# A change to a kernel

A Trainium2 kernel in raw Bass. Each change is traced through the code before it is run; then its result is given, and at the end why.

## The inputs

From the reference program:

~~~python
kernel_name = 'mk_gnn_preln_d1_gnn_r64_02fad3'
_drawn_inputs = setup_inputs
def setup_inputs(seed: int=0):
    np.random.seed(seed)
    _w = jnp.asarray
    def _rec_inputs():
        import jax
        import jax.numpy as jnp
        _gk = jax.random.key(seed)
        x = -0.000929 + 1 * jax.random.normal(jax.random.fold_in(_gk, 1), (100000, 32), jnp.float32)
        src = jax.random.randint(jax.random.fold_in(_gk, 2), (25000,), 0, 100000, jnp.int32)
        dst = jax.random.randint(jax.random.fold_in(_gk, 3), (25000,), 0, 100000, jnp.int32)
        _o = jnp.argsort(dst, stable=True)
        src = src[_o]
        dst = dst[_o]
        edge_attr_4 = 0.00086875 + 0.999764 * jax.random.normal(jax.random.fold_in(_gk, 11), (25000, 4), jnp.float32)
        edge_attr_8 = jax.random.uniform(jax.random.fold_in(_gk, 12), (25000, 8), jnp.float32, 0.0, 1)
        return (x, src, dst, edge_attr_4, edge_attr_8)
    x, src, dst, edge_attr_4, edge_attr_8 = _rec_inputs()
    def _L0_gnn_setup():
        import jax, jax.numpy as jnp
        import numpy as np
        N = 512
        E = 8192
        MUL = 8
        NB = 8
        HR = 64
        NTP = 4 * MUL * MUL
        AVG_NEI = 16.0
        INV_SQRT3 = 1.0 / np.sqrt(3.0)
        ALPHA = 1.0 / np.sqrt(2.0 * MUL)
        key = jax.random.key(seed)
        ks = jax.random.split(key, 12)
        h = jax.random.normal(ks[0], (N, 4 * MUL), jnp.float32)
        edge_index = jax.random.randint(ks[1], (2, E), 0, N)
        edge_sh = jax.random.normal(ks[2], (E, 4), jnp.float32)
        edge_radial = jax.random.uniform(ks[3], (E, NB), jnp.float32)
        def lin(k, fi, fo):
            return (jax.random.normal(k, (fi, fo), jnp.float32) / np.sqrt(fi)).astype(jnp.float32)
        W1 = lin(ks[4], NB, HR)
        b1 = jnp.zeros((HR,), jnp.float32)
        W2 = lin(ks[5], HR, HR)
        b2 = jnp.zeros((HR,), jnp.float32)
        W3 = lin(ks[6], HR, NTP)
        b3 = jnp.zeros((NTP,), jnp.float32)
        Ws = jax.random.normal(ks[7], (MUL, MUL), jnp.float32)
        Wv = jax.random.normal(ks[8], (MUL, MUL), jnp.float32)
        return dict(h=h, edge_index=edge_index, edge_sh=edge_sh, edge_radial=edge_radial, n_atoms=N, W1=W1, b1=b1, W2=W2, b2=b2, W3=W3, b3=b3, Ws=Ws, Wv=Wv)
    _L0_gnn_all = _L0_gnn_setup()
    _L0_gnn_in = {k: v for k, v in _L0_gnn_all.items() if k in ('W1', 'b1', 'W2', 'b2', 'W3', 'b3', 'Ws', 'Wv')}
    del _L0_gnn_all
    return {'x': x, 'src': src, 'dst': dst, 'edge_attr_4': edge_attr_4, 'edge_attr_8': edge_attr_8, 'L0_gnn_W1': _L0_gnn_in['W1'], 'L0_gnn_b1': _L0_gnn_in['b1'], 'L0_gnn_W2': _L0_gnn_in['W2'], 'L0_gnn_b2': _L0_gnn_in['b2'], 'L0_gnn_W3': _L0_gnn_in['W3'], 'L0_gnn_b3': _L0_gnn_in['b3'], 'L0_gnn_Ws': _L0_gnn_in['Ws'], 'L0_gnn_Wv': _L0_gnn_in['Wv']}
def setup_inputs(seed=0):
    import zlib
    import numpy as np
    out = dict(_drawn_inputs(seed))
    spreads = {'L0_gnn_b1': (0.0, 0.8), 'L0_gnn_b2': (0.0, 2.0), 'L0_gnn_b3': (0.0, 2.0)}
    factors = {'edge_attr_4': 3.787,
     'edge_attr_8': 8.0,
     'L0_gnn_W1': 4.731,
     'L0_gnn_W2': 4.337,
     'L0_gnn_W3': 3.972,
     'L0_gnn_Ws': 8.0,
     'L0_gnn_Wv': 6.018}
    for name, (base, spread) in spreads.items():
        noise = np.random.default_rng([zlib.crc32(name.encode()), seed]).standard_normal(out[name].shape)
        drawn = base * np.exp(spread * noise) if base else spread * noise
        out[name] = jnp.asarray(drawn.astype(out[name].dtype))
    for name, factor in factors.items():
        out[name] = (out[name] * factor).astype(out[name].dtype)
    return out
~~~

## The kernel

This version passes the check below. Parts that the changes do not touch are left out, as marked.

~~~python
import numpy as np
import concourse.bass as bass
from concourse import mybir
from contextlib import ExitStack
def gnn_layer(nc, x, src, dst, edge_sh, edge_radial, W1, b1, W2, b2, W3, b3, Ws, Wv, out):
    f32, bf16, i32 = mybir.dt.float32, mybir.dt.bfloat16, mybir.dt.int32
    ALU = mybir.AluOpType
    ACT = mybir.ActivationFunctionType
    X = mybir.AxisListType.X
    ds = bass.ds
    P = 128
    N, D = x.shape
    E = src.shape[0]
    MUL = Ws.shape[0]
    NB, HR = W1.shape
    NTP = W3.shape[1]
    EPS = 1e-5
    SCALE = float(1.0 / np.sqrt(2.0 * MUL) / np.sqrt(16.0))
    INV_SQRT3 = float(1.0 / np.sqrt(3.0))
    SELF = float(1.0 / np.sqrt(MUL))
    R = 16
    FULL = N // (P * R)
    CH = [(c * P * R, P, R) for c in range(FULL)]
# ... lines 24 to 28 left out
    NCH = len(CH)
    XS = 8
    DBODY = 8
    DLOOP = FULL // DBODY
    T = E // P
    TAIL = E - T * P
    UT, BT = 8, 4
    NU = T // UT
    NQ = 2 * NU + 1
    assert T + 1 == NU * UT + BT and TAIL > 0
    EARLY = NU // 2
    assert EARLY * 4 == FULL
    DR = D + 1
    BW = BT * P
    HL = (NU // 2 - 2) // 2
    NS = 4
# ... lines 45 to 50 left out
    with ctx:
        def sb(name, shape, dt=f32):
            return ctx.enter_context(nc.sbuf_tensor(name, shape, dt))
        def sem(name):
            return ctx.enter_context(nc.semaphore(name))
        ident = sb("ident", [P, P])
        center = sb("center", [P, P])
# ... lines 58 to 60 left out
        w1big = sb("w1big", [P, 4, P])
# ... lines 62 to 78 left out
        xin = sb("xin", [P, XS, R * D])
        oc = sb("oc", [P, XS, R * D])
        xTs = sb("xTs", [P, 2, R * D])
        rT = sb("rT", [P, 2, R * D])
        sqT = sb("sqT", [P, 2, R * D])
        nstd = sb("nstd", [P, 2, R])
        nrstd = sb("nrstd", [P, 2, R])
        src_slot = [sb(f"src_slot{i}", [P, UT], i32) for i in range(3)]
        xg = [sb(f"xg{i}", [P, UT * D]) for i in range(3)]
# ... lines 88 to 112 left out
        first = sb("first", [P, BT])
# ... lines 114 to 116 left out
        ps = ctx.enter_context(nc.psum_tensor("ps", [P, 8 * 512], f32))
        def bank(b, n=1):
            return ps[:, b * 512:(b + n) * 512]
        psXT = [bank(0), bank(1)]
        psXC = [bank(2), bank(3)]
        psY = [bank(4), bank(5)]
        psV = [bank(6)[:, 0:R], bank(7)[:, 0:R]]
        psTP = [bank(0, 2), bank(2, 2)]
        psMLP = bank(4)
        psER = bank(5)[:, 0:P]
        psDT = bank(6)
        psSUM = bank(7)[:, 0:BT * DR]
        names = """selfw_zero zeroed w_loaded selfw_loaded selfw_scaled selfw_placed pool_const dve_const b3_split b3_placed
            spare_stored landed dst_pad dst_loaded dst_cast sh_loaded
            xT_ready xT_copied xc_ready rs_done v_ready y_ready std_done rstd_done y_used o_done
            gsum_done gc_done gsq_done gvar_done gstd_done grstd_done h_done
            erT_ready erT_copied l1_ready x1_done l2_ready x2_done
            dot_done coef_done tp_ready prod_done red_done outer_done msg_done
# ... lines 135 to 137 left out
        x_loaded = [sem(f"x_loaded{i}") for i in range(XS)]
# ... lines 139 to 142 left out
        def rows(ap, c, base):
            _, p, r = CH[min(base, NCH - 1)]
            r0 = c * (P * R) if base < FULL else CH[base][0]
            return ap[ds(r0, p * r), :].rearrange("(p r) d -> p (r d)", p=p), p, r * D
        def unit_slot(odd):
            return 1 if odd else 2
        def unit_count(half, odd):
            return half + (EARLY // 2 + 1 if odd else 1)
        block = ctx.enter_context(nc.Block())
        @block.sync
        def _(sp):
            def load_src(u, slot):
                sp.dma_start(src_slot[slot][:, :], src_main[:, ds(u * UT, UT)]).then_inc(src_loaded[slot], 16)
            def load_er(u, slot):
                sp.dma_start(er[slot][:, 0:UT * NB], er_main[:, ds(u * UT * NB, UT * NB)])\
                  .then_inc(er_loaded[slot], 16)
            def load_x(c, base):
                if base >= XS:
                    sp.wait_ge(s["o_done"], c - XS + 1)
                v, p, n = rows(x_v, c, base)
                sp.dma_start(xin[0:p, base % XS, 0:n], v).then_inc(x_loaded[base % XS], 16)
            def store(c, base):
                sp.wait_ge(s["o_done"], c + 1)
                v, p, n = rows(out, c, base)
                sp.dma_start(v, oc[0:p, base % XS, 0:n]).then_inc(stored[base % XS], 16)
            lt = T - NU * UT
            for c in range(2):
# ... lines 170 to 175 left out
            for g in range(4):
                sp.dma_start(wself[g * D:(g + 1) * D, g * D:(g + 1) * D], wself32[:, :]).then_inc(s["selfw_placed"], 16)
            sp.wait_ge(s["zeroed"], 1)
            for k in range(UT):
                sp.wait_ge(s["xT_ready"], k + 1)
                if k < 4:
                    load_x(k + 4, k + 4)
                if k == 0:
                    for h in range(2):
                        sp.dma_start(b3f[:, h * NTP:(h + 1) * NTP], b3.rearrange("(a n) -> a n", a=1)).then_inc(s["w_loaded"], 16)
                        sp.dma_start(w3blk[h * HR:(h + 1) * HR, h * NTP:(h + 1) * NTP], W3).then_inc(s["w_loaded"], 16)
                if k == 1:
                    for h in range(2):
                        sp.dma_start(w2blk[h * HR:(h + 1) * HR, h * HR:(h + 1) * HR], W2).then_inc(s["w_loaded"], 16)
                        sp.dma_start(b1col[h * HR:(h + 1) * HR, :], b1.rearrange("(n a) -> n a", a=1)).then_inc(s["w_loaded"], 16)
                        sp.dma_start(b2col[h * HR:(h + 1) * HR, :], b2.rearrange("(n a) -> n a", a=1)).then_inc(s["w_loaded"], 16)
                if k == 2:
                    sp.dma_start(dst_i[:, 0:T], dst_main).then_inc(s["dst_loaded"], 16)
                    sp.dma_start(sh_all[:, 0:T * 4], sh_main).then_inc(s["sh_loaded"], 16)
                sp.dma_start(w1big[k * NB:(k + 1) * NB, k // 2, (k % 2) * HR:(k % 2 + 1) * HR], W1)\
                  .then_inc(s["w_loaded"], 16)
            load_src(EARLY + 1, 2)
            load_er(0, 0)
            load_er(1, 1)
            sp.dma_start(er[2][:, 0:lt * NB], er_main[:, NU * UT * NB:T * NB]).then_inc(s["erlast_loaded"], 16)
            sp.dma_start(er[2][0:TAIL, lt * NB:(lt + 1) * NB], edge_radial[T * P:E, :]).then_inc(s["erlast_loaded"], 16)
            sp.dma_start(sh_all[0:TAIL, T * 4:T * 4 + 4], edge_sh[T * P:E, :]).then_inc(s["sh_loaded"], 16)
            sp.wait_ge(s["dst_pad"], 1)
            sp.dma_start(dst_i[0:TAIL, T:T + 1], dst[T * P:E].rearrange("(n a) -> n a", a=1)).then_inc(s["dst_loaded"], 16)
            sp.dma_start(out[N:N + BT * P, :].rearrange("(p r) d -> p (r d)", p=P), spare0[:, :]).then_inc(s["spare_stored"], 16)
            def node_pass(i, first):
                for k in range(DBODY):
                    c = i * DBODY + k
# ... lines 209 to 231 left out
            def edge_pass(v, half, odd, tiles):
                for h in range(2):
                    sp.wait_ge(s["erT_ready"], 2 * v + h + 1)
                    load_er(2 * v + 2 + h, h)
                slot = unit_slot(odd)
                if tiles:
                    sp.wait_ge(gathered[slot], unit_count(half, odd) * 16 * UT)
                if tiles == UT:
                    load_src(EARLY + 3 + v, slot)
                elif tiles:
                    sp.dma_start(src_slot[slot][:, 0:lt], src_main[:, NU * UT:T]).then_inc(src_loaded[slot], 16)
                    sp.dma_start(src_slot[slot][0:TAIL, lt:lt + 1], src[T * P:E].rearrange("(n a) -> n a", a=1))\
                      .then_inc(src_loaded[slot], 16)
# ... lines 245 to 254 left out
        def _(pool):
# ... lines 256 to 259 left out
            def gather(t, slot):
                pool.indirect_dma_start(xg[slot][:, t * D:(t + 1) * D], None, x,
                                        bass.IndirectOffsetOnAxis(ap=src_slot[slot][:, t:t + 1], axis=0))\
                    .then_inc(gathered[slot], 16)
            def gather_early(i, first):
                for slot in range(2):
                    pool.wait_ge(src_loaded[slot], 16 * (i + 1))
                    if not first:
                        pool.wait_ge(s["gc_done"], 2 * i + slot - 1)
                        pool.nop(nofuse=True)
                    for t in range(UT):
                        gather(t, slot)
# ... lines 272 to 286 left out
            def scatter(q, k):
                pool.wait_ge(s["idx_done"], q + 1)
                if k != 0:
                    pool.wait_ge(s["scattered"], q * 16 * BT)
                pool.nop(nofuse=True).then_inc(s["landed"], 1)
                for a in range(BT):
                    pool.indirect_dma_start(out, bass.IndirectOffsetOnAxis(ap=idx_i[:, k % NS, a:a + 1], axis=0),
                                            sums[:, k % NS, a * DR:a * DR + D], None, compute_op=ALU.add)\
                        .then_inc(s["scattered"], 16)
            def edge_pass(v, half, odd, first, tiles):
                slot, nodd = unit_slot(1 - odd), 1 - odd
                if tiles:
                    pool.wait_ge(src_loaded[slot], 16 * unit_count(half + odd, nodd) + (16 if tiles < UT else 0))
                    pool.wait_ge(s["gc_done"], EARLY + v + 1)
                    pool.nop(nofuse=True)
                for k in range(4):
                    for t in (2 * k, 2 * k + 1):
                        if t < tiles:
                            gather(t, slot)
                    scatter(4 * v + k, k if first else k + 4)
            for k in range(XS):
                pool.wait_ge(stored[k], 16 * len(range(k, NCH, XS)))
            pool.wait_ge(s["spare_stored"], 16)
            edge_pass(0, 0, 0, True, UT)
# ... lines 311 to 318 left out
        def _(act):
            def copy_xT(c, base):
                _, p, r = CH[base]
                n = r // 4 * P if base >= FULL else R * D
                act.wait_ge(s["xT_ready"], c + 1)
                if base >= 2:
                    act.wait_ge(s["xc_ready"], c - 1)
                act.activation(xTs[:, base % 2, 0:n], psXT[base % 2][:, 0:n], ACT.Copy).then_inc(s["xT_copied"], 1)
            def relu_square(c, base):
                _, p, r = CH[base]
                n = r // 4 * P if base >= FULL else R * D
                act.wait_ge(s["xc_ready"], c + 1)
                if base >= 2:
                    act.wait_ge(s["y_ready"], c - 1)
                act.activation(sqT[:, base % 2, 0:n], psXC[base % 2][:, 0:n], ACT.Square)
                act.activation(rT[:, base % 2, 0:n], psXC[base % 2][:, 0:n], ACT.Relu).then_inc(s["rs_done"], 1)
            def node_std(c, base):
                _, p, r = CH[base]
                act.wait_ge(s["v_ready"], c + 1)
                if base >= 2:
                    act.wait_ge(s["rstd_done"], c - 1)
                act.activation(nstd[0:p, base % 2, 0:r], psV[base % 2][0:p, 0:r], ACT.Sqrt,
                               bias=epscol[0:p, :]).then_inc(s["std_done"], 1)
            def feat_square(n, w=UT * D):
                act.wait_ge(s["gc_done"], n + 1)
                act.activation(gsq[:, 0:w], gc[:, 0:w], ACT.Square).then_inc(s["gsq_done"], 1)
            def feat_std(n, w=UT):
                act.wait_ge(s["gvar_done"], n + 1)
                act.activation(gstd[:, 0:w], gvar[:, 0:w], ACT.Sqrt, bias=epscol[:, :], scale=1.0 / D)\
                   .then_inc(s["gstd_done"], 1)
# ... lines 349 to 351 left out
                with nc.allow_non_contiguous_dma(reason="64 weights"):
                    act.dma_start(wself32[MUL + i:D:3, MUL + i:D:3], Wv).then_inc(s["selfw_loaded"], 16)
            act.wait_ge(s["dve_const"], 1)
            def node_step(c, base, i, feats=True):
                if base < NCH:
                    copy_xT(c, base)
                if 1 <= base <= NCH:
                    relu_square(c - 1, base - 1)
                if 2 <= base <= NCH + 1:
                    node_std(c - 2, base - 2)
                if feats and base % 4 == 1:
                    feat_square(2 * i + base % 8 // 4)
                if feats and base % 4 == 3:
                    feat_std(2 * i + base % 8 // 4)
            for k in range(DBODY):
                node_step(k, k, 0)
                if k == 6:
                    act.wait_ge(s["b3_split"], 1)
                    act.dma_start(b3rows[1:2, :], b3mid[:, :]).then_inc(s["b3_placed"], 16)
                    act.dma_start(b3rows[2:3, :], b3lo[:, :]).then_inc(s["b3_placed"], 16)
# ... lines 372 to 376 left out
            def mlp_in(u, k):
                act.wait_ge(s["erT_ready"], u + 1)
                if k > 0:
                    act.wait_ge(s["l1_ready"], u)
                act.activation(erT[:, :], psER, ACT.Copy).then_inc(s["erT_copied"], 1)
            def mlp_one(u, k, w=4 * P):
                act.wait_ge(s["l1_ready"], u + 1)
                if k > 0:
                    act.wait_ge(s["l2_ready"], u)
                act.activation(x1[:, 0:w], psMLP[:, 0:w], ACT.Silu, bias=b1col[:, :]).then_inc(s["x1_done"], 1)
            def mlp_two(u, k, w=4 * P):
                act.wait_ge(s["l2_ready"], u + 1)
                if k > 1:
                    act.wait_ge(s["tp_ready"], 2 * u - 2)
                act.activation(x2[:, k % 2, 0:w], psMLP[:, 0:w], ACT.Silu, bias=b2col[:, :]).then_inc(s["x2_done"], 1)
            def copy_sums(q, k):
                act.wait_ge(s["sum_ready"], q + 1)
                if k >= NS:
                    act.wait_ge(s["landed"], q - NS + 2)
                act.activation(sums[:, k % NS, :], psSUM, ACT.Copy).then_inc(s["sums_done"], 1)
            def dst_col(q, k):
                if k >= NS:
                    act.wait_ge(s["sq_done"], q - NS + 1)
                act.activation(dcol[:, k % NS, :], dst_f[:, ds(q * BT, BT)], ACT.Copy).then_inc(s["dcol_done"], 1)
            def dst_square(q, k):
                act.wait_ge(s["dT_ready"], q + 1)
# ... lines 403 to 421 left out
                    m = act.activation(e[:, o], dsq[:, o], ACT.Relu, bias=onecol[:, :], scale=-1.0,
                                       accum_out=lcnt[:, k % NS, b:b + 1])
                m.then_inc(s["eq_done"], 1)
            act.wait_ge(s["dst_cast"], 1)
            dst_col(0, 0)
            dst_col(1, 1)
            act.wait_ge(s["w_loaded"], 16 * (2 + 8 + UT))
            mlp_in(0, 0)
            mlp_one(0, 0)
# ... lines 431 to 437 left out
            def edge_pass(v, first, last):
                n = EARLY + 1 + v
                for h in range(2):
                    u, k = 2 * v + h, (h if first else h + 4)
                    q, kq = 2 * u, 2 * k
                    end = last and h == 1
                    if h == 0 and not first:
                        feat_std(n - 1)
                    if not end:
                        mlp_in(u + 2, k + 2)
                    if not (first and h == 0):
                        copy_sums(q - 1, kq - 1)
                    dst_square(q + 1, kq + 1)
                    if not end:
                        mlp_one(u + 2, k + 2, 2 * P if last else 4 * P)
                        dst_col(q + 3, kq + 3)
                    dst_equal(q + 1, kq + 1)
                    if h == 1:
                        feat_square(n, BT * D if last else UT * D)
                    copy_sums(q, kq)
                    dst_square(q + 2, kq + 2)
                    if not end:
                        mlp_two(u + 2, k + 2, 2 * P if last else 4 * P)
                        dst_col(q + 4, kq + 4)
                    dst_equal(q + 2, kq + 2)
# ... lines 463 to 468 left out
            copy_sums(NQ - 1, NQ - 1)
        @block.tensor
        def _(pe):
            def transposes(c, base):
                _, p, r = CH[base]
                pe.wait_ge(x_loaded[base % XS], 16 * ((c - base % XS) // XS + 1) if isinstance(c, int)
                           else loaded_count(c, base))
                if base >= 2:
                    pe.wait_ge(s["xT_copied"], c - 1)
                for g in range(r // 4):
                    m = pe.transpose(psXT[base % 2][:, g * P:g * P + p], xin[0:p, base % XS, g * P:(g + 1) * P],
                                     ident[0:p, 0:p])
                m.then_inc(s["xT_ready"], 1)
            loaded = {}
            def loaded_count(c, base):
                return loaded["i"] * (16 * DBODY // XS) + 16 * ((base - DBODY) // XS + 1)
            def centre(c, base):
                _, p, r = CH[base]
                pe.wait_ge(s["xT_copied"], c + 1)
                if base >= 2:
                    pe.wait_ge(s["rs_done"], c - 1)
                n = r // 4 * P
                pe.matmul(psXC[base % 2][:, 0:n], center[:, :], xTs[:, base % 2, 0:n], start=True, stop=True)\
                  .then_inc(s["xc_ready"], 1)
            def products(c, base):
                _, p, r = CH[base]
                pe.wait_ge(s["rs_done"], c + 1)
                if base >= 2:
                    pe.wait_ge(s["std_done"], c - 1)
                    pe.wait_ge(s["y_used"], c - 1)
                for g in range(r // 4):
                    m = pe.matmul(psV[base % 2][0:p, 4 * g:4 * g + 4], sqT[:, base % 2, g * P:g * P + p], ones_g[:, :],
                                  start=True, stop=True)
                m.then_inc(s["v_ready"], 1)
                for g in range(r // 4):
                    m = pe.matmul(psY[base % 2][0:p, g * P:(g + 1) * P], rT[:, base % 2, g * P:g * P + p], wself[:, :],
                                  start=True, stop=True)
                m.then_inc(s["y_ready"], 1)
            def node_step(c, base):
                if base < NCH:
                    transposes(c, base)
                if 1 <= base <= NCH:
                    centre(c - 1, base - 1)
                if 2 <= base <= NCH + 1:
                    if base == 2:
                        pe.wait_ge(s["selfw_placed"], 64)
                    products(c - 2, base - 2)
            pe.wait_ge(s["pool_const"], 2)
            pe.wait_ge(s["dve_const"], 2)
            for k in range(DBODY):
                node_step(k, k)
            with pe.Fori(1, DLOOP) as i:
                loaded["i"] = i
                for k in range(DBODY):
                    node_step(i * DBODY + k, k + DBODY)
            for c in range(FULL, NCH + 2):
                node_step(c, c)
            def er_turn(u, k, slot, loads):
                if slot < 2:
                    pe.wait_ge(er_loaded[slot], 16 * loads)
                else:
                    pe.wait_ge(s["erlast_loaded"], 32)
                if k > 0:
                    pe.wait_ge(s["erT_copied"], u)
                pe.transpose(psER, er[slot][:, :], ident[:, :]).then_inc(s["erT_ready"], 1)
            def layer1(u, k, pairs=4):
                pe.wait_ge(s["erT_copied"], u + 1)
                if k > 0:
                    pe.wait_ge(s["x2_done"], u)
                for j in range(pairs):
                    m = pe.matmul(psMLP[:, j * P:(j + 1) * P], w1big[:, j, :], erT[:, :], start=True, stop=True)
                m.then_inc(s["l1_ready"], 1)
            def layer2(u, k, pairs=4):
                pe.wait_ge(s["x1_done"], u + 1)
                pe.matmul(psMLP[:, 0:pairs * P], w2blk[:, :], x1[:, 0:pairs * P], start=True, stop=True)\
                  .then_inc(s["l2_ready"], 1)
# ... lines 545 to 554 left out
            def dst_rows(q, k):
                pe.wait_ge(s["dcol_done"], q + 1)
                if k >= 1:
                    pe.wait_ge(s["sq_done"], q)
                for b in range(BT):
                    m = pe.transpose(psDT[:, b * P:(b + 1) * P], dcol[:, k % NS, b:b + 1].to_broadcast([P, P]), ident[:, :])
                m.then_inc(s["dT_ready"], 1)
# ... lines 562 to 583 left out
            def edge_pass(v, first, last):
                for h in range(2):
                    u, k = 2 * v + h, (h if first else h + 4)
                    q, kq = 2 * u, 2 * k
                    end = last and h == 1
                    layer3(q + 1, kq + 1, u)
                    dst_rows(q + 1, kq + 1)
                    if not end:
                        er_turn(u + 2, k + 2, 2 if last else h, v + 2)
                    if not (first and h == 0):
                        sum_batch(q - 1, kq - 1)
                    if not end:
                        layer1(u + 2, k + 2, 2 if last else 4)
                    layer3(q + 2, kq + 2, u + 1)
                    dst_rows(q + 2, kq + 2)
                    sum_batch(q, kq)
                    if not end:
                        layer2(u + 2, k + 2, 2 if last else 4)
# ... lines 602 to 608 left out
        def _(dve):
# ... lines 610 to 630 left out
            dve.wait_ge(s["pool_const"], 2)
            dve.tensor_tensor(center[:, :], center[:, :], ident[:, :], ALU.add).then_inc(s["dve_const"], 1)
            dve.wait_ge(s["selfw_loaded"], 64)
            dve.tensor_scalar(wself32[:, :], wself32[:, :], SELF, None, ALU.mult).then_inc(s["selfw_scaled"], 1)
            def scale_weights():
                dve.wait_ge(s["w_loaded"], 16 * (2 + 8 + UT))
                for w in (w3blk, b3f):
                    v = w[:, :].rearrange("p (h n) -> p h n", h=2)
                    dve.tensor_scalar(v[:, :, 0:MUL * MUL], v[:, :, 0:MUL * MUL], SCALE, None, ALU.mult)
                    dve.tensor_scalar(v[:, :, 2 * MUL * MUL:NTP], v[:, :, 2 * MUL * MUL:NTP], SCALE, None, ALU.mult)
                    m = dve.tensor_scalar(v[:, :, MUL * MUL:2 * MUL * MUL], v[:, :, MUL * MUL:2 * MUL * MUL],
                                          SCALE * INV_SQRT3, None, ALU.mult)
                    m.then_inc(s["b3_scaled"], 1)
                dve.wait_ge(s["b3_scaled"], 2)
                dve.tensor_copy(b3rows[0:1, :], b3f[:, :]).then_inc(s["b3_scaled"], 1)
                dve.wait_ge(s["b3_scaled"], 3)
                dve.tensor_tensor(b3f[:, :], b3f[:, :], b3rows[0:1, :], ALU.subtract).then_inc(s["b3_scaled"], 1)
                dve.wait_ge(s["b3_scaled"], 4)
                dve.tensor_copy(b3mid[:, :], b3f[:, :]).then_inc(s["b3_scaled"], 1)
                dve.wait_ge(s["b3_scaled"], 5)
                dve.tensor_tensor(b3r[:, :], b3f[:, :], b3mid[:, :], ALU.subtract).then_inc(s["b3_scaled"], 1)
                dve.wait_ge(s["b3_scaled"], 6)
                dve.tensor_copy(b3lo[:, :], b3r[:, :]).then_inc(s["b3_split"], 1)
            def node_out(c, base):
                _, p, r = CH[base]
                dve.wait_ge(s["std_done"], c + 1)
                dve.reciprocal(nrstd[0:p, base % 2, 0:r], nstd[0:p, base % 2, 0:r]).then_inc(s["rstd_done"], 1)
                dve.wait_ge(s["y_ready"], c + 1)
                dve.wait_ge(s["rstd_done"], c + 1)
                if base >= XS:
                    dve.wait_ge(stored[base % XS], store_count(c, base))
                o = oc[0:p, base % XS, 0:r * D].rearrange("p (r d) -> p r d", d=D)
                dve.tensor_tensor(o, psY[base % 2][0:p, 0:r * D].rearrange("p (r d) -> p r d", d=D),
                                  nrstd[0:p, base % 2, 0:r].rearrange("p (r a) -> p r a", a=1).to_broadcast([p, r, D]),
                                  ALU.mult).then_inc(s["y_used"], 1)
                dve.wait_ge(s["y_used"], c + 1)
                dve.tensor_tensor(oc[0:p, base % XS, 0:r * D], oc[0:p, base % XS, 0:r * D], xin[0:p, base % XS, 0:r * D],
                                  ALU.add).then_inc(s["o_done"], 1)
            loop = {}
            def store_count(c, base):
                if isinstance(c, int):
                    return 16 * (c // XS)
                return loop["i"] * (16 * DBODY // XS) + 16 * ((base - DBODY) // XS)
            def gathered_rows(slot, w):
                return xg[slot][:, 0:w * D].rearrange("p (t d) -> p t d", d=D)
            def feat_sum(n, slot, count, w=UT):
                dve.wait_ge(gathered[slot], count)
                dve.tensor_reduce(gsum[:, 0:w], gathered_rows(slot, w), X, ALU.add).then_inc(s["gsum_done"], 1)
            def feat_centre(n, slot, w=UT):
                dve.wait_ge(s["gsum_done"], n + 1)
                dve.scalar_tensor_tensor(out=gc[:, 0:w * D].rearrange("p (t d) -> p t d", d=D),
                                         in0=gsum[:, 0:w].rearrange("p (t a) -> p t a", a=1).to_broadcast([P, w, D]),
                                         scalar=-1.0 / D, in1=gathered_rows(slot, w), op0=ALU.mult, op1=ALU.add)\
                   .then_inc(s["gc_done"], 1)
            def feat_var(n, w=UT):
                dve.wait_ge(s["gsq_done"], n + 1)
                dve.tensor_reduce(gvar[:, 0:w], gsq[:, 0:w * D].rearrange("p (t d) -> p t d", d=D), X, ALU.add)\
                   .then_inc(s["gvar_done"], 1)
            def feat_rstd(n, w=UT):
                dve.wait_ge(s["gstd_done"], n + 1)
                dve.reciprocal(grstd[:, 0:w], gstd[:, 0:w]).then_inc(s["grstd_done"], 1)
            def feat_scale(n, w=UT):
                dve.wait_ge(s["grstd_done"], n + 1)
                dve.scalar_tensor_tensor(out=h_all[:, ds(n * (UT * D), w * D)].rearrange("p (t d) -> p t d", d=D),
                                         in0=gc[:, 0:w * D].rearrange("p (t d) -> p t d", d=D), scalar=0.0,
                                         in1=grstd[:, 0:w].rearrange("p (t a) -> p t a", a=1).to_broadcast([P, w, D]),
                                         op0=ALU.max, op1=ALU.mult).then_inc(s["h_done"], 1)
            def node_step(c, base, i, feats=True):
                if 2 <= base <= NCH + 1:
                    node_out(c - 2, base - 2)
                if feats:
                    n, slot = 2 * i + base % 8 // 4, base % 8 // 4
                    if base % 4 == 0:
                        feat_sum(n, slot, (i + 1) * (16 * UT))
                        feat_centre(n, slot)
                    if base % 4 == 2:
                        feat_var(n)
                    if base % 4 == 3:
                        feat_rstd(n)
                        feat_scale(n)
            for k in range(DBODY):
                node_step(k, k, 0)
                if k == 4:
                    scale_weights()
            dve.wait_ge(s["pool_const"], 4)
            dve.tensor_copy(trash[:, :], trash_i[:, :])
# ... lines 717 to 730 left out
                    node_step(i * DBODY + k, k + DBODY, i)
            for c in range(FULL, NCH + 2):
                node_step(c, c, DLOOP)
            def coefs(u, k, w=UT):
                t0 = u * UT
                hs = h_all[:, ds(t0 * D, w * D)].rearrange("p (t d) -> p t d", d=D)[:, :, 0:MUL]
                hv = h_all[:, ds(t0 * D, w * D)].rearrange("p (t d) -> p t d", d=D)[:, :, MUL:D]
                sh = sh_all[:, ds(t0 * 4, w * 4)].rearrange("p (t k) -> p t k", k=4)
                c = coef[:, k % 2, 0:w, :]
                dp = dotp[:, 0:w * 24].rearrange("p (t u i) -> p t u i", u=MUL, i=3)
                dve.tensor_tensor(dp, hv.rearrange("p t (u i) -> p t u i", i=3),
                                  sh[:, :, 1:4].rearrange("p t (a i) -> p t a i", a=1).to_broadcast([P, w, MUL, 3]),
                                  ALU.mult)
                m = dve.tensor_tensor(c[:, :, 0:MUL], hs, sh[:, :, 0:1].to_broadcast([P, w, MUL]), ALU.mult)
                m.then_inc(s["dot_done"], 1)
                dve.tensor_tensor(c[:, :, 3 * MUL:6 * MUL].rearrange("p t (i u) -> p t i u", i=3),
                                  hv.rearrange("p t (u i) -> p t i u", i=3),
                                  sh[:, :, 0:1].rearrange("p t (a i) -> p t a i", a=1).to_broadcast([P, w, 3, MUL]),
                                  ALU.mult)
                dve.tensor_copy(c[:, :, 2 * MUL:3 * MUL], hs)
                dve.wait_ge(s["dot_done"], u + 1)
                dve.tensor_reduce(c[:, :, MUL:2 * MUL], dp, X, ALU.add).then_inc(s["coef_done"], 1)
            def index_rank(q, k):
                dve.wait_ge(s["sums_done"], q + 1)
                rank = sums[:, k % NS, :].rearrange("p (t d) -> p t d", d=DR)[:, :, D]
                dve.scalar_tensor_tensor(out=first[:, :], in0=rank, scalar=rank_max[:, :], in1=dmt_all[:, ds(q * BT, BT)],
                                         op0=ALU.is_lt, op1=ALU.mult).then_inc(s["first_done"], 1)
            def index_later(q, k):
                dve.wait_ge(s["eq_done"], q + 1)
                dve.wait_ge(s["first_done"], q + 1)
                dve.scalar_tensor_tensor(out=idx_f[:, :], in0=lcnt[:, k % NS, :], scalar=0.5, in1=first[:, :],
                                         op0=ALU.is_lt, op1=ALU.mult).then_inc(s["idxf_done"], 1)
            def index_out(q, k):
                dve.wait_ge(s["idxf_done"], q + 1)
                dve.tensor_tensor(idx_i[:, k % NS, :], idx_f[:, :], trash[:, :], ALU.add).then_inc(s["idx_done"], 1)
            def products(q, k, u):
                r = k % 2
                w = psTP[k % 2].rearrange("p (t n) -> p t n", n=NTP)
                c = coef[:, k // 2 % 2, r * BT:(r + 1) * BT, :]
                dve.wait_ge(s["tp_ready"], q + 1)
                dve.wait_ge(s["coef_done"], u + 1)
                dve.tensor_tensor(prod[:, :, 0:192].rearrange("p t (g w) -> p t g w", w=MUL),
                                  w[:, :, 0:192].rearrange("p t (g w) -> p t g w", w=MUL),
                                  c[:, :, 0:24].rearrange("p t (g a) -> p t g a", a=1).to_broadcast([P, BT, 24, MUL]), ALU.mult)
                for i in range(3):
                    m = dve.tensor_tensor(prod[:, :, 192 + 64 * i:256 + 64 * i].rearrange("p t (g w) -> p t g w", w=MUL),
                                          w[:, :, 192:256].rearrange("p t (g w) -> p t g w", w=MUL),
                                          c[:, :, 24 + 8 * i:32 + 8 * i].rearrange("p t (g a) -> p t g a", a=1)
                                          .to_broadcast([P, BT, MUL, MUL]), ALU.mult)
                m.then_inc(s["prod_done"], 1)
            def sum_vectors(q, k):
                dve.wait_ge(s["prod_done"], q + 1)
                dve.tensor_reduce(red[:, :, :, :], prod[:, :, 128:384].rearrange("p t (g u w) -> p t g w u", u=MUL, w=MUL),
                                  X, ALU.add).then_inc(s["red_done"], 1)
            def sum_scalars(q, k):
                if k >= 2:
                    dve.wait_ge(s["sum_ready"], q - 1)
                dve.tensor_reduce(msg[:, k % 2, :, 0:MUL], prod[:, :, 0:128].rearrange("p t (u w) -> p t w u", w=MUL),
                                  X, ALU.add)
            def outer_product(q, k):
                dve.wait_ge(s["red_done"], q + 1)
                sh1 = sh_all[:, ds(q * (BT * 4), BT * 4)].rearrange("p (t k) -> p t k", k=4)[:, :, 1:4]
                dve.tensor_tensor(outer[:, :, :].rearrange("p t (w i) -> p t w i", i=3),
                                  red[:, :, 0, :].rearrange("p t (w a) -> p t w a", a=1).to_broadcast([P, BT, MUL, 3]),
                                  sh1.rearrange("p t (a i) -> p t a i", a=1).to_broadcast([P, BT, MUL, 3]), ALU.mult)\
                   .then_inc(s["outer_done"], 1)
            def vectors(q, k):
                dve.wait_ge(s["outer_done"], q + 1)
                dve.tensor_tensor(msg[:, k % 2, :, MUL:D].rearrange("p t (w i) -> p t w i", i=3),
                                  outer[:, :, :].rearrange("p t (w i) -> p t w i", i=3),
                                  red[:, :, 1:4, :].rearrange("p t i w -> p t w i"), ALU.add).then_inc(s["msg_done"], 1)
            dve.wait_ge(s["sh_loaded"], 32)
            def edge_pass(v, half, odd, first, last):
                n = EARLY + 1 + v
                fw = BT if last else UT
                slot = unit_slot(odd)
                count = unit_count(half, odd) * (16 * UT) - (16 * (UT - BT) if last else 0)
                for h in range(2):
                    u, ku = 2 * v + h, (h if first else h + 4)
                    dve.wait_ge(s["h_done"], n - 1 + h)
                    coefs(u, ku)
                    for r in range(2):
                        q, k = 2 * u + r, 2 * ku + r
                        ready = not (first and h == 0)
                        products(q, k, u)
                        if h == 1 and r == 0:
                            feat_sum(n, slot, count, fw)
                        if ready:
                            index_rank(q - 2, k - 2)
                        sum_vectors(q, k)
                        if h == 1 and r == 0:
                            feat_centre(n, slot, fw)
                        if ready:
                            index_later(q - 2, k - 2)
                        sum_scalars(q, k)
                        if ready:
                            index_out(q - 2, k - 2)
                        outer_product(q, k)
                        if not first and h == 0 and r == 1:
                            feat_rstd(n - 1)
                        if h == 1 and r == 1:
                            feat_var(n, fw)
                        vectors(q, k)
                        if not first and h == 0 and r == 1:
                            feat_scale(n - 1)
            edge_pass(0, 0, 0, True, False)
            with dve.Fori(0, HL) as i:
# ... lines 838 to 860 left out
_INS = ["x", "src", "dst", "edge_attr_4", "edge_attr_8", "L0_gnn_W1", "L0_gnn_b1", "L0_gnn_W2", "L0_gnn_b2",
        "L0_gnn_W3", "L0_gnn_b3", "L0_gnn_Ws", "L0_gnn_Wv"]
def kernel(**inputs):
# ... lines 864 to 869 left out
    for name in _INS:
        a = _np.ascontiguousarray(inputs[name])
        arrays[f"in_{name}_dram"] = a
        args.append(nc.dram_tensor(f"in_{name}_dram", a.shape, _mybir.dt.from_np(a.dtype), kind="ExternalInput").ap())
    n, d = inputs["x"].shape
    spare = 4 * 128
    args.append(nc.dram_tensor("out_dram", (n + spare, d), _mybir.dt.float32, kind="ExternalOutput").ap())
# ... lines 877 to 880 left out
~~~

## The check

Each version is built for the chip and then run in the instruction-level simulator with its race detector on. The run must end, and the outputs must be finite and agree with the reference within bounds. A version can fail by a data race, a semaphore race, a deadlock, NaN or inf, wrong values, a read of memory that it has not written, or a refusal by the build. The simulator fills memory that was never written with NaN and refuses most reads of bytes that still belong to an earlier tile.

## Change 1, to the kernel above

~~~diff
--- before.py
+++ after.py
@@ -81,6 +81,8 @@
         xTs = sb("xTs", [P, 2, R * D])
         rT = sb("rT", [P, 2, R * D])
         sqT = sb("sqT", [P, 2, R * D])
+        nsum = sb("nsum", [P, 2, R])
+        xc = sb("xc", [P, 2, R * D])
         nstd = sb("nstd", [P, 2, R])
         nrstd = sb("nrstd", [P, 2, R])
         src_slot = [sb(f"src_slot{i}", [P, UT], i32) for i in range(3)]
@@ -120,7 +122,7 @@
         psXT = [bank(0), bank(1)]
         psXC = [bank(2), bank(3)]
         psY = [bank(4), bank(5)]
-        psV = [bank(6)[:, 0:R], bank(7)[:, 0:R]]
+        psV = [bank(6)[:, 0:R], bank(6)[:, R:2 * R]]
         psTP = [bank(0, 2), bank(2, 2)]
         psMLP = bank(4)
         psER = bank(5)[:, 0:P]
@@ -128,7 +130,7 @@
         psSUM = bank(7)[:, 0:BT * DR]
         names = """selfw_zero zeroed w_loaded selfw_loaded selfw_scaled selfw_placed pool_const dve_const b3_split b3_placed
             spare_stored landed dst_pad dst_loaded dst_cast sh_loaded
-            xT_ready xT_copied xc_ready rs_done v_ready y_ready std_done rstd_done y_used o_done
+            xsum_done xc_done xT_ready xT_copied xc_ready rs_done v_ready y_ready std_done rstd_done y_used o_done
             gsum_done gc_done gsq_done gvar_done gstd_done grstd_done h_done
             erT_ready erT_copied l1_ready x1_done l2_ready x2_done
             dot_done coef_done tp_ready prod_done red_done outer_done msg_done
@@ -176,10 +178,9 @@
             for g in range(4):
                 sp.dma_start(wself[g * D:(g + 1) * D, g * D:(g + 1) * D], wself32[:, :]).then_inc(s["selfw_placed"], 16)
             sp.wait_ge(s["zeroed"], 1)
-            for k in range(UT):
+            for k in range(4):
                 sp.wait_ge(s["xT_ready"], k + 1)
-                if k < 4:
-                    load_x(k + 4, k + 4)
+                load_x(k + 4, k + 4)
                 if k == 0:
                     for h in range(2):
                         sp.dma_start(b3f[:, h * NTP:(h + 1) * NTP], b3.rearrange("(a n) -> a n", a=1)).then_inc(s["w_loaded"], 16)
@@ -192,8 +193,9 @@
                 if k == 2:
                     sp.dma_start(dst_i[:, 0:T], dst_main).then_inc(s["dst_loaded"], 16)
                     sp.dma_start(sh_all[:, 0:T * 4], sh_main).then_inc(s["sh_loaded"], 16)
-                sp.dma_start(w1big[k * NB:(k + 1) * NB, k // 2, (k % 2) * HR:(k % 2 + 1) * HR], W1)\
-                  .then_inc(s["w_loaded"], 16)
+                for t in (2 * k, 2 * k + 1):
+                    sp.dma_start(w1big[t * NB:(t + 1) * NB, t // 2, (t % 2) * HR:(t % 2 + 1) * HR], W1)\
+                      .then_inc(s["w_loaded"], 16)
             load_src(EARLY + 1, 2)
             load_er(0, 0)
             load_er(1, 1)
@@ -321,17 +323,24 @@
                 _, p, r = CH[base]
                 n = r // 4 * P if base >= FULL else R * D
                 act.wait_ge(s["xT_ready"], c + 1)
-                if base >= 2:
-                    act.wait_ge(s["xc_ready"], c - 1)
-                act.activation(xTs[:, base % 2, 0:n], psXT[base % 2][:, 0:n], ACT.Copy).then_inc(s["xT_copied"], 1)
+                if base >= 4:
+                    act.wait_ge(s["xc_ready"], c - 3)
+                act.activation(xTs[:, base // 2 % 2, 0:n], psXT[0][:, 0:n], ACT.Copy).then_inc(s["xT_copied"], 2)
             def relu_square(c, base):
                 _, p, r = CH[base]
                 n = r // 4 * P if base >= FULL else R * D
-                act.wait_ge(s["xc_ready"], c + 1)
+                if base % 2 == 0:
+                    act.wait_ge(s["xc_ready"], c + 1)
+                    src_bank = psXC[base // 2 % 2]
+                else:
+                    act.wait_ge(s["xT_ready"], c + 1)
+                    src_bank = psXT[1]
                 if base >= 2:
                     act.wait_ge(s["y_ready"], c - 1)
-                act.activation(sqT[:, base % 2, 0:n], psXC[base % 2][:, 0:n], ACT.Square)
-                act.activation(rT[:, base % 2, 0:n], psXC[base % 2][:, 0:n], ACT.Relu).then_inc(s["rs_done"], 1)
+                q = src_bank[:, 0:n] if p == P else src_bank[:, 0:p]
+                m = n if p == P else p
+                act.activation(sqT[:, base % 2, 0:m], q, ACT.Square)
+                act.activation(rT[:, base % 2, 0:m], q, ACT.Relu).then_inc(s["rs_done"], 1)
             def node_std(c, base):
                 _, p, r = CH[base]
                 act.wait_ge(s["v_ready"], c + 1)
@@ -352,20 +361,20 @@
                 with nc.allow_non_contiguous_dma(reason="64 weights"):
                     act.dma_start(wself32[MUL + i:D:3, MUL + i:D:3], Wv).then_inc(s["selfw_loaded"], 16)
             act.wait_ge(s["dve_const"], 1)
-            def node_step(c, base, i, feats=True):
-                if base < NCH:
+            def node_step(c, base, i):
+                if base < NCH and base % 2 == 0:
                     copy_xT(c, base)
                 if 1 <= base <= NCH:
                     relu_square(c - 1, base - 1)
                 if 2 <= base <= NCH + 1:
                     node_std(c - 2, base - 2)
-                if feats and base % 4 == 1:
-                    feat_square(2 * i + base % 8 // 4)
-                if feats and base % 4 == 3:
-                    feat_std(2 * i + base % 8 // 4)
+                if base >= 4 and base % 4 == 0:
+                    feat_square(2 * i + base % 8 // 4 - 1)
+                if base >= 4 and base % 4 == 1:
+                    feat_std(2 * i + base % 8 // 4 - 1)
             for k in range(DBODY):
                 node_step(k, k, 0)
-                if k == 6:
+                if k == 7:
                     act.wait_ge(s["b3_split"], 1)
                     act.dma_start(b3rows[1:2, :], b3mid[:, :]).then_inc(s["b3_placed"], 16)
                     act.dma_start(b3rows[2:3, :], b3lo[:, :]).then_inc(s["b3_placed"], 16)
@@ -422,6 +431,7 @@
                     m = act.activation(e[:, o], dsq[:, o], ACT.Relu, bias=onecol[:, :], scale=-1.0,
                                        accum_out=lcnt[:, k % NS, b:b + 1])
                 m.then_inc(s["eq_done"], 1)
+            feat_square(EARLY)
             act.wait_ge(s["dst_cast"], 1)
             dst_col(0, 0)
             dst_col(1, 1)
@@ -441,7 +451,7 @@
                     u, k = 2 * v + h, (h if first else h + 4)
                     q, kq = 2 * u, 2 * k
                     end = last and h == 1
-                    if h == 0 and not first:
+                    if h == 0:
                         feat_std(n - 1)
                     if not end:
                         mlp_in(u + 2, k + 2)
@@ -469,32 +479,41 @@
             copy_sums(NQ - 1, NQ - 1)
         @block.tensor
         def _(pe):
+            loop = {}
             def transposes(c, base):
                 _, p, r = CH[base]
-                pe.wait_ge(x_loaded[base % XS], 16 * ((c - base % XS) // XS + 1) if isinstance(c, int)
-                           else loaded_count(c, base))
-                if base >= 2:
-                    pe.wait_ge(s["xT_copied"], c - 1)
+                if base % 2 == 0:
+                    pe.wait_ge(x_loaded[base % XS], loaded_count(c, base))
+                    rows_in = xin[0:p, base % XS, :]
+                    if base >= 2:
+                        pe.wait_ge(s["xT_copied"], c - 1)
+                else:
+                    pe.wait_ge(s["xc_done"], c + 1)
+                    rows_in = xc[0:p, base // 2 % 2, :]
+                    if base >= 2:
+                        pe.wait_ge(s["rs_done"], c - 1)
                 for g in range(r // 4):
-                    m = pe.transpose(psXT[base % 2][:, g * P:g * P + p], xin[0:p, base % XS, g * P:(g + 1) * P],
+                    m = pe.transpose(psXT[base % 2][:, g * P:g * P + p], rows_in[:, g * P:(g + 1) * P],
                                      ident[0:p, 0:p])
                 m.then_inc(s["xT_ready"], 1)
-            loaded = {}
             def loaded_count(c, base):
-                return loaded["i"] * (16 * DBODY // XS) + 16 * ((base - DBODY) // XS + 1)
+                if isinstance(c, int):
+                    return 16 * (c // XS + 1)
+                return loop["i"] * (16 * DBODY // XS) + 16 * ((base - DBODY) // XS + 1)
             def centre(c, base):
                 _, p, r = CH[base]
                 pe.wait_ge(s["xT_copied"], c + 1)
-                if base >= 2:
-                    pe.wait_ge(s["rs_done"], c - 1)
+                if base >= 4:
+                    pe.wait_ge(s["rs_done"], c - 3)
                 n = r // 4 * P
-                pe.matmul(psXC[base % 2][:, 0:n], center[:, :], xTs[:, base % 2, 0:n], start=True, stop=True)\
-                  .then_inc(s["xc_ready"], 1)
+                pe.matmul(psXC[base // 2 % 2][:, 0:n], center[:, :], xTs[:, base // 2 % 2, 0:n], start=True, stop=True)\
+                  .then_inc(s["xc_ready"], 2)
             def products(c, base):
                 _, p, r = CH[base]
                 pe.wait_ge(s["rs_done"], c + 1)
+                if base >= 1:
+                    pe.wait_ge(s["std_done"], c)
                 if base >= 2:
-                    pe.wait_ge(s["std_done"], c - 1)
                     pe.wait_ge(s["y_used"], c - 1)
                 for g in range(r // 4):
                     m = pe.matmul(psV[base % 2][0:p, 4 * g:4 * g + 4], sqT[:, base % 2, g * P:g * P + p], ones_g[:, :],
@@ -507,7 +526,7 @@
             def node_step(c, base):
                 if base < NCH:
                     transposes(c, base)
-                if 1 <= base <= NCH:
+                if 1 <= base <= NCH and base % 2 == 1:
                     centre(c - 1, base - 1)
                 if 2 <= base <= NCH + 1:
                     if base == 2:
@@ -518,7 +537,7 @@
             for k in range(DBODY):
                 node_step(k, k)
             with pe.Fori(1, DLOOP) as i:
-                loaded["i"] = i
+                loop["i"] = i
                 for k in range(DBODY):
                     node_step(i * DBODY + k, k + DBODY)
             for c in range(FULL, NCH + 2):
@@ -651,6 +670,22 @@
                 dve.tensor_tensor(b3r[:, :], b3f[:, :], b3mid[:, :], ALU.subtract).then_inc(s["b3_scaled"], 1)
                 dve.wait_ge(s["b3_scaled"], 6)
                 dve.tensor_copy(b3lo[:, :], b3r[:, :]).then_inc(s["b3_split"], 1)
+            def centre_rows(c, base):
+                _, p, r = CH[base]
+                dve.wait_ge(x_loaded[base % XS], loaded_count(c, base))
+                xr = xin[0:p, base % XS, 0:r * D].rearrange("p (r d) -> p r d", d=D)
+                k = base // 2 % 2
+                dve.tensor_reduce(nsum[0:p, k, 0:r], xr, X, ALU.add).then_inc(s["xsum_done"], 2)
+                if base >= 4:
+                    dve.wait_ge(s["xT_ready"], c - 3)
+                dve.wait_ge(s["xsum_done"], c + 1)
+                dve.scalar_tensor_tensor(out=xc[0:p, k, 0:r * D].rearrange("p (r d) -> p r d", d=D),
+                                         in0=nsum[0:p, k, 0:r].rearrange("p (r a) -> p r a", a=1).to_broadcast([p, r, D]),
+                                         scalar=-1.0 / D, in1=xr, op0=ALU.mult, op1=ALU.add).then_inc(s["xc_done"], 2)
+            def loaded_count(c, base):
+                if isinstance(c, int):
+                    return 16 * (c // XS + 1)
+                return loop["i"] * (16 * DBODY // XS) + 16 * ((base - DBODY) // XS + 1)
             def node_out(c, base):
                 _, p, r = CH[base]
                 dve.wait_ge(s["std_done"], c + 1)
@@ -695,22 +730,23 @@
                                          in0=gc[:, 0:w * D].rearrange("p (t d) -> p t d", d=D), scalar=0.0,
                                          in1=grstd[:, 0:w].rearrange("p (t a) -> p t a", a=1).to_broadcast([P, w, D]),
                                          op0=ALU.max, op1=ALU.mult).then_inc(s["h_done"], 1)
-            def node_step(c, base, i, feats=True):
+            def node_step(c, base, i):
+                if base % 2 == 0 and base + 1 < NCH:
+                    centre_rows(c + 1, base + 1)
                 if 2 <= base <= NCH + 1:
                     node_out(c - 2, base - 2)
-                if feats:
-                    n, slot = 2 * i + base % 8 // 4, base % 8 // 4
-                    if base % 4 == 0:
-                        feat_sum(n, slot, (i + 1) * (16 * UT))
-                        feat_centre(n, slot)
-                    if base % 4 == 2:
-                        feat_var(n)
-                    if base % 4 == 3:
-                        feat_rstd(n)
-                        feat_scale(n)
+                n, slot = 2 * i + base % 8 // 4, base % 8 // 4
+                if base >= 4 and base % 4 == 1:
+                    feat_var(n - 1)
+                if base >= 4 and base % 4 == 3:
+                    feat_rstd(n - 1)
+                    feat_scale(n - 1)
+                if base % 4 == 3:
+                    feat_sum(n, slot, (i + 1) * (16 * UT))
+                    feat_centre(n, slot)
             for k in range(DBODY):
                 node_step(k, k, 0)
-                if k == 4:
+                if k == 6:
                     scale_weights()
             dve.wait_ge(s["pool_const"], 4)
             dve.tensor_copy(trash[:, :], trash_i[:, :])
@@ -731,6 +767,7 @@
                     node_step(i * DBODY + k, k + DBODY, i)
             for c in range(FULL, NCH + 2):
                 node_step(c, c, DLOOP)
+            feat_var(EARLY)
             def coefs(u, k, w=UT):
                 t0 = u * UT
                 hs = h_all[:, ds(t0 * D, w * D)].rearrange("p (t d) -> p t d", d=D)[:, :, 0:MUL]
@@ -826,12 +863,12 @@
                         if ready:
                             index_out(q - 2, k - 2)
                         outer_product(q, k)
-                        if not first and h == 0 and r == 1:
+                        if h == 0 and r == 1:
                             feat_rstd(n - 1)
                         if h == 1 and r == 1:
                             feat_var(n, fw)
                         vectors(q, k)
-                        if not first and h == 0 and r == 1:
+                        if h == 0 and r == 1:
                             feat_scale(n - 1)
             edge_pass(0, 0, 0, True, False)
             with dve.Fori(0, HL) as i:
~~~

### Trace

1. The hunks in order:
   - SBUF gains `nsum` and `xc`.
   - `psV[1]` moves from bank 7 to bank 6, columns 16 to 31.
   - Semaphores `xsum_done` and `xc_done` are added.
   - SP start-up runs 4 trips, with two `w1big` copies per trip.
   - ACT `copy_xT` runs on even chunks only and increments by 2. `relu_square` reads `psXC` for even chunks and `psXT[1]` for odd ones.
   - ACT feature steps move later by part of a unit, and the b3 DMAs move to k == 7. `feat_square(EARLY)` and a first `feat_std` are added.
   - PE odd chunks transpose `xc`, and `centre` runs on even chunks only with increments of 2. `products` waits `std_done` >= c.
   - DVE gains `centre_rows`, the feature steps shift, `scale_weights` moves to k == 6, and `feat_var(EARLY)` and a first rstd/scale are added.

2. Constants: FULL = 100000 // 2048 = 48, DLOOP = 6, T = 195, TAIL = 40, NU = 24, EARLY = 12. The remaining 1696 rows are cut in lines left out. The printed `r // 4 * P` fits 128x12 followed by 40x4, so NCH = 50, but those lines are not visible. Growth is 4096 + 128 bytes per partition, and the full sum cannot be formed.

3. Do two `psV` halves in one bank collide? PE writes bank 6 in `products(c)` while ACT `node_std(c-1)` could be reading it. The Trainium skill page on PSUM makes any such pair in one bank and quadrant an error, disjoint columns included. The new `if base >= 1: pe.wait_ge(s["std_done"], c)` means `node_std(c-1)` has finished. `node_std(c)` itself waits `v_ready` >= c+1. The bank is exclusive. Each matmul has `start=True` and nothing accumulates across calls, so cleared bits do no harm.

4. Counts in steps of 2. After even c, `xT_copied` is c+2. `centre(c)` waits c+1, which the previous even chunk (value c) does not meet. `transposes(c)` for even c waits c-1; chunk c-2 gives c and chunk c-4 gives c-2, so only the right one meets it. `xc_ready` behaves alike: `relu_square` waits c+1, and `copy_xT` waits c-3, met by `centre(c-4)` giving c-2. For odd c, `xsum_done` and `xc_done` reach exactly c+1. Each semaphore has one producing engine issuing in order. The Trainium skill overview says compute semaphores step by 1; whether that bars a step of 2 is not settled there. The increment takes a number, as the DMA ones do, so this stays a small build risk.

5. Slots. `xc`, `nsum`, `xTs` and `psXC` use `base // 2 % 2`, so reuse is at distance 4.
   - `xc`: `dve.wait_ge(s["xT_ready"], c - 3)` means transposes 0 to c-4 are done.
   - `nsum`: the reduce is issued before that wait. Could the c-4 reader still run? DVE step c-2 waited `y_ready` >= c-3 in `node_out(c-4)`, and that chain passes through `xc_done` of c-4. This orders it.
   - `xTs`: `xc_ready` >= c-3.
   - `psXC`: `rs_done` >= c-3, which is `relu_square(c-4)`.
   - `psXT[1]`: odd transposes wait `rs_done` >= c-1, which is `relu_square(c-2)`.
   - `sqT` and `rT` keep `y_ready` >= c-1.

6. `xin` for odd chunks is first read by DVE, after `x_loaded[base % XS]` >= `loaded_count`. For c = 1 this is 16. In loop i = 3, base 9 it is 48+0+16 = 64, the fourth load of slot 1. For c = 49 it is 112, the seventh. The overwrite waits `o_done`, incremented on DVE after `node_out`, later than `centre_rows`. The `nsum` read follows `dve.wait_ge(s["xsum_done"], c + 1)`, so the same-engine read-after-write is fenced. Both SBUF inputs start at partition 0.

7. Can the odd path deadlock? PE step b (odd) needs `xc_done` of b, which is the first thing in DVE step b-1. DVE step b-2 ends with `node_out(b-4)`, needing `products(b-4)` from PE step b-2. ACT step b-1 supplies `rs_done` b-1 from `relu_square(b-2)`, needing only `transposes(b-2)`. `products(b-2)` needs `node_std(b-3)` from ACT step b-1, which needs `products(b-3)` of PE step b-1. Every edge here points to an earlier step, or from DVE or ACT to PE in the same step.

8. Start-up. SP trips wait `xT_ready` 1 to 4. `transposes(3)` needs `centre_rows(3)` in DVE step 2, with no dependence on weights. `w_loaded` receives 4 + 6 + 8 = 18 DMAs, equal to 2 + 8 + UT. `scale_weights` runs after DVE step 6; ACT waits `b3_split` after step 7. DVE step 6 needs `std_done` 5 from ACT step 6, so there is no cycle. `centre_rows(7)` needs load 7, issued after `xT_ready` 4.

9. Features. DVE base 3: sum/centre(0); ACT base 4: square(0); DVE base 5: var(0); ACT base 5: std(0), after `node_std(3)` that DVE `node_out(3)` needs; DVE base 7: rstd/scale(0), then sum/centre(1) on slot 1. With i = 1, base 8 squares 2-1 = 1, and base 11 sums unit 2 on slot 0 with count 256. With i = 5, base 15 sums unit 11. Tail, i = 6: base 48 square(11), base 49 var and std(11), base 51 scale(11) then sum(12) on slot 0 with count 896. `gc` is overwritten only after `feat_scale` of the previous unit, which itself follows `gsq_done`. `gsq`, `gvar` and `gstd` close through the same chain.

10. Unit 12 finishes late. ACT `feat_square(EARLY)` waits `gc_done` 13, DVE `feat_var(EARLY)` waits `gsq_done` 13, ACT `feat_std(12)` opens edge pass 0, and DVE does rstd/scale(12) at h = 0, r = 1. Waits on `h_done` are n-1+h: 12 at h = 0 (units 0 to 11 done) and 13 at h = 1, after that scale. `feat_centre(13)` comes at h = 1, after `gc` is free. The count agrees. Pool waits `gc_done` 13 for slot 1, and DVE supplies it in the node tail.

11. Tail shapes. For 40x4 the transpose writes `psXT[1][:, 0:40]`, `relu_square` takes m = 40, and `products` reads 40 columns. For a narrow chunk with r above 4 this would miss groups, but the cut is left out, and `n = r // 4 * P` being special for the tail argues against r = 16. `base + 1 < NCH` gives `centre_rows(49)` at base 48, and `centre(48)` runs at base 49.

12. Handover of banks. Chunk 49 now leaves `psV` in bank 6, which `dst_rows(0)` writes. It waits `dcol_done` 1, and ACT issues `dst_col(0, 0)` after `node_std(49)`. ACT is strict FIFO, and that copy's completion follows the earlier read. Bank 1's last reader is now `relu_square(49)`, also on ACT before the x2 work. `layer3` is partly left out, so its first wait is not shown. `node_pass` is also partly left out. Feature centring at base 7 instead of 4 delays `gc_done`, and any SP wait tied to it is unseen; no printed line forms a cycle.

13. Weighing: no printed line gives a fault. The riskiest new access is the shared bank 6, closed by `pe.wait_ge(s["std_done"], c)`. Next is the odd transpose from `xc`, closed by `xc_done` >= c+1. What remains is the step of 2, the unseen tail cut and the unseen SP waits. The forecast is a pass.

Verdict before the run: it passes the check (chance of passing: 82 in 100).

### Result

The version passed the check.

## Why change 1 passed

A near version deadlocked:

~~~text
DeadlockException: Deadlock detected!
simulate(): machine quiescent with 18 timeline(s) still parked — deadlock:
  core 0 I-1276: parked on SemWait { wait: SyncWait { sync_type: semaphore, id: 131, ant_name: Some("gvar_done"), wait_mode: sem_ge_imm, wait_value: Some(1), wait_reg: None }, receive_overhead_ns: 8 }
  core 0 I-1937: parked on SemWait { wait: SyncWait { sync_type: semaphore, id: 117, ant_name: Some("xc_done"), wait_mode: sem_ge_imm, wait_value: Some(8), wait_reg: None }, receive_overhead_ns: 12 }
[cut]
~~~

From that version to this one:

~~~diff
--- before.py
+++ after.py
@@ -179,8 +179,7 @@
                 sp.dma_start(wself[g * D:(g + 1) * D, g * D:(g + 1) * D], wself32[:, :]).then_inc(s["selfw_placed"], 16)
             sp.wait_ge(s["zeroed"], 1)
-            for k in range(UT):
+            for k in range(4):
                 sp.wait_ge(s["xT_ready"], k + 1)
-                if k < 4:
-                    load_x(k + 4, k + 4)
+                load_x(k + 4, k + 4)
                 if k == 0:
                     for h in range(2):
@@ -195,6 +194,7 @@
                     sp.dma_start(dst_i[:, 0:T], dst_main).then_inc(s["dst_loaded"], 16)
                     sp.dma_start(sh_all[:, 0:T * 4], sh_main).then_inc(s["sh_loaded"], 16)
-                sp.dma_start(w1big[k * NB:(k + 1) * NB, k // 2, (k % 2) * HR:(k % 2 + 1) * HR], W1)\
-                  .then_inc(s["w_loaded"], 16)
+                for t in (2 * k, 2 * k + 1):
+                    sp.dma_start(w1big[t * NB:(t + 1) * NB, t // 2, (t % 2) * HR:(t % 2 + 1) * HR], W1)\
+                      .then_inc(s["w_loaded"], 16)
             load_src(EARLY + 1, 2)
             load_er(0, 0)
@@ -375,5 +375,5 @@
             for k in range(DBODY):
                 node_step(k, k, 0)
-                if k == 6:
+                if k == 7:
                     act.wait_ge(s["b3_split"], 1)
                     act.dma_start(b3rows[1:2, :], b3mid[:, :]).then_inc(s["b3_placed"], 16)
@@ -747,5 +747,5 @@
             for k in range(DBODY):
                 node_step(k, k, 0)
-                if k == 4:
+                if k == 6:
                     scale_weights()
             dve.wait_ge(s["pool_const"], 4)
~~~

The easiest place to break was start-up. Odd transposes now wait on DVE through `pe.wait_ge(s["xc_done"], c + 1)`, while `scale_weights()` holds DVE until `w_loaded` reaches 16 * 18 = 288.

In the near version SP issued one `w1big` copy per trip of `range(UT)`, the last behind `xT_ready` >= 8. `transposes(7)` needs `xc_done` 8, made by `centre_rows(7)` at the head of DVE step 6. DVE sat in `scale_weights()` after step 4, with `xc_done` at 6. The message prints one link of that ring, a wait for `xc_done` 8 (I-1937); the `w_loaded` and `xT_ready` waits are not in the printed part and follow from the code. The wait for `gvar_done` 1 (I-1276) is likely ACT's `feat_std(0)`, since `feat_var(0)` is in DVE step 5. The rule is from the code: in-order streams wait on each other.

Here `for k in range(4):` with `for t in (2 * k, 2 * k + 1):` needs only `xT_ready` 4. `transposes(3)` takes `xc_done` 4 from DVE step 2. `if k == 6:` also places `centre_rows(7)` before the weights. By the waits either change alone likely breaks the ring; not run.

The old kernel had the 8-trip loop and `k == 4`, but all its transposes read `xin`. From DVE's node steps its PE waited for no more than `y_used` 3 to reach step 7, which DVE step 4 supplies.

On a chip. No chip run of this version is shown, and a pass in the simulator leaves that open.

The trace in hindsight. The forecast was right. Step 8 decided it: SP waits only to `xT_ready` 4, `centre_rows(3)` is in DVE step 2, and the 18 copies match the wait. Its "no dependence on weights" holds only for `w_loaded`: PE step 2 waits `selfw_placed` 64 and DVE waits `selfw_loaded` 64 before its node steps, but SP issues the `selfw_placed` copies before its loop, so no ring follows.

Step 7 is false twice. "ends with node_out(b-4)": in odd steps from 3 on, feature work follows `node_out`. "needing only `transposes(b-2)`": `relu_square(b-2)` also waits `y_ready` >= b-3, supplied by `products(b-4)` in PE step b-2, so its conclusion stands.

Steps 2 and 11 rest on the left-out chunk cut, step 12 partly on `layer3` and `node_pass`. The pass settles, for this checker, the doubts over increments of 2 and the unseen SP waits.

To carry over. When a change makes start-up transposes depend on DVE work, check that no wait earlier in DVE's stream needs DMAs that SP issues only after those transposes.
